# A change to a kernel

A Trainium2 kernel in raw Bass. Each change is traced through the code before it is run; then its result is given, and at the end why.

## The inputs

From the reference program:

~~~python
kernel_name = 'mk_seq_postln_d2_jaxref_r8_0f54eb'
~~~

The reference program's inputs, by name, type and shape:

~~~text
L0_attn_x: float32 [1, 2048, 128]
L0_attn_W_dkv: float32 [128, 32]
L0_attn_W_uk: float32 [32, 512]
L0_attn_W_uv: float32 [32, 512]
L0_attn_W_dq: float32 [128, 64]
L0_attn_W_uq: float32 [64, 512]
L0_attn_W_qr: float32 [64, 256]
L0_attn_W_kr: float32 [128, 32]
L0_attn_W_out: float32 [512, 128]
L0_attn_idx_wq: float32 [128, 256]
L0_attn_idx_wk: float32 [128, 64]
L0_attn_idx_w: float32 [4]
L0_attn_raw_delta: float32 [16]
L0_ffn_w_router: float32 [128, 32]
L0_ffn_w_gate: float32 [32, 128, 128]
L0_ffn_w_up: float32 [32, 128, 128]
L0_ffn_w_down: float32 [32, 128, 128]
L1_attn_gate_W: float32 [1152, 128]
L1_attn_value_W: float32 [128, 128]
L1_attn_gamma: float32 [128]
L1_attn_beta: float32 [128]
L1_ffn_Wg: float32 [8, 128]
L1_ffn_W1: float32 [8, 128, 88]
L1_ffn_W3: float32 [8, 128, 88]
L1_ffn_W2: float32 [8, 88, 128]
L1_ffn_Ws1: float32 [128, 176]
L1_ffn_Ws3: float32 [128, 176]
L1_ffn_Ws2: float32 [176, 128]
~~~

## The kernel

This version passes the check below. Parts that the changes do not touch are left out, as marked.

~~~python
from contextlib import ExitStack
import numpy as np
import concourse.bass as bass
from concourse import mybir
F32 = mybir.dt.float32
BF16 = mybir.dt.bfloat16
F16 = mybir.dt.float16
U32 = mybir.dt.uint32
ALU = mybir.AluOpType
ACT = mybir.ActivationFunctionType
P = 128
L = 2048
D = 128
NT = L // P
CKV, CQ = 32, 64
NH, DH, DR = 8, 64, 32
HALF = DR // 2
NIH = 4
KTS, LW = 96, 64
NSEL = KTS - LW
SCALE = (DH + DR) ** -0.5
ROPE_BASE = 10000.0
QB = 16
NB = P // QB
GPB = 4
NG = NB * GPB
WIN = QB + LW
# ... lines 28 to 32 left out
NSLOT = E0 * C0
EG = 4
NEG = E0 // EG
NXB = 4
NEW = 5
ONE_HOT = (1, 2, 4)
KTM = max(ONE_HOT, default=0) + 1
KW = 3 * DR
GW = GPB * KW
RING_G, RING_X = 21, 3
RING = RING_G + RING_X
NVS, NOH = 7, 6
# ... lines 45 to 47 left out
SHIFTS = (0, -32, -16, -4, -1, 1, 4, 16, 32)
NGATE = len(SHIFTS)
ROLL = 32
E1, H1 = 8, 88
HID = (E1 + 2) * H1
NHB = -(-HID // P)
HLAST = HID - P * (NHB - 1)
BLOCKS = (NHB - 1,) + tuple(range(NHB - 1))
WR = 32
CH = 512
NCH = L // CH
TPC = CH // P
LN_EPS = 1e-5
# ... lines 61 to 77 left out
def index_plan():
# ... lines 79 to 93 left out
    def lay(level):
        plan, done_at, top_end, n, left = {}, {0: N0}, {0: N0}, N0 + 2, 0.0
        for item in items:
            m = chunk_base(item[1]) + item[2]
            first = N0
            if item[0] == "sum":
                first = done_at[m - 1] + 2 if n >= -6 else done_at[m - 2] + 2 if m >= 2 else N0
            if item[0] == "sum" and item[2] == 0 and item[1] >= 2:
                first = max(first, top_end[item[1] - 2] + 3)
# ... lines 103 to 120 left out
    for t in range(2, NT):
        for c in range(chunks_of(t)):
            m = chunk_base(t) + c
            last = done_at[m] - 2
            first = max(last - 1, done_at[m - 2] if m >= 2 else N0, done_at[m - 1] - 2 if m >= 1 else N0)
# ... lines 126 to 131 left out
C_ID = 0
# ... lines 133 to 144 left out
def shape_constants():
# ... lines 146 to 153 left out
    first = np.broadcast_to(w[None, :] < LW, (P, WIN))
    for base, loc in ((C_MASK, local), (C_MASK0, first)):
# ... lines 156 to 178 left out
def program(nc, dram, out):
    with ExitStack() as ctx:
# ... lines 181 to 185 left out
        val_rows_h = nc.dram_tensor("val_rows", (PAD + L, CKV), F32, kind="Internal")
        val_rows = val_rows_h.ap()
        idx_rows = nc.dram_tensor("idx_rows", (max(len(ONE_HOT), 1), P, NSEL), F16, kind="Internal").ap()
        xslots = nc.dram_tensor("xslots", (NSLOT, D), F32, kind="Internal").ap()
        yslots = nc.dram_tensor("yslots", (NSLOT, D), F32, kind="Internal").ap()
        cst = sb("cst", [P, C_N])
        ident = cst[:, C_ID:C_ID + P]
# ... lines 193 to 219 left out
        G = sb("G", [P, 2 * NG * P])
# ... lines 221 to 231 left out
        SC = sb("SC", [P, 2, L])
        top = sb("top", [P, 4, 8])
        QF = sb("QF", [P, NH, P])
# ... lines 235 to 238 left out
        KT = sb("KT", [P, 2, GPB, P])
        S = sb("S", [P, 2, NS])
        PR = sb("PR", [P, 4, 2 * P])
# ... lines 242 to 244 left out
        OT = ot_region[0:2 * CKV, 0:NH * P].rearrange("p (a h b q) -> p a h b q", a=2, h=NH // 2, b=NB)
# ... lines 246 to 250 left out
        mv = sb("mv", [P, TPC, 2])
# ... lines 252 to 264 left out
        slot_out = sb("slot_out", [P, NT], U32)
# ... lines 266 to 277 left out
        w_value = kiT[:, 0:D]
        w_gates = kiT[:, D:D * (1 + NGATE)]
# ... lines 280 to 294 left out
        psK = ctx.enter_context(nc.psum_tensor("psK", [P, CH], F32))
        psX = ctx.enter_context(nc.psum_tensor("psX", [P, CH], F32))
        psS = [ctx.enter_context(nc.psum_tensor(f"psS{i}", [P, CH], F32)) for i in range(2)]
        psP = ctx.enter_context(nc.psum_tensor("psP", [P, CH], F32))
        psI = [ctx.enter_context(nc.psum_tensor(f"psI{i}", [P, CH], F32)) for i in range(2)]
        psM = ctx.enter_context(nc.psum_tensor("psM", [P, CH], F32))
        PX = psX[:, 0:P]
        PY = psS[1][:, 3 * P:4 * P]
        names = """ld_cst ld_tab ld_x ld_x2 ld_w ld_raw ld_late zeroed zslots kv_mm
# ... lines 304 to 306 left out
            y_mm bn ln_a x1_n x1d x1_t x1_cp lg_mm lg_e rt_a rt cum_mm lg_cp rte plc slots_ready ld_l1
# ... lines 308 to 314 left out
        def load_experts(sp, k):
            for i, w in enumerate(("w_gate", "w_up", "w_down")):
                sp.dma_start(w_ex[k % NEW][:, i, :, :],
                             dram[w][EG * k:EG * (k + 1)].rearrange("e h f -> h e f")).then_inc(s_we[k % NEW], 16)
        def rotary_angles(eng, link, tmp, tables):
            cd = dlt[:, 6:7, 0:HALF].to_broadcast([P, NT, HALF])
            sd = dlt[:, 7:8, 0:HALF].to_broadcast([P, NT, HALF])
            for k in tables:
                c, sn = tab[:, 2 * k, :, :], tab[:, 2 * k + 1, :, :]
                for dst, a, b, op in ((2 * k, c, sn, ALU.subtract), (2 * k + 1, sn, c, ALU.add)):
                    link(eng.tensor_tensor(tmp[:, 0, :, :], a, cd, ALU.mult))
                    link(eng.tensor_tensor(tmp[:, 1, :, :], b, sd, ALU.mult))
                    link(eng.tensor_tensor(rot[:, dst, :, :], tmp[:, 0, :, :], tmp[:, 1, :, :], op))
        def proj_banks(c):
            return [psI[0], psI[1], psK, psX] if c == 0 else [psS[1], psP, psK, psX]
        def scatter(pool, t):
            pool.wait_ge(s["slots_ready"], t + 1)
            pool.indirect_dma_start(
                xslots, bass.IndirectOffsetOnAxis(ap=slot_in[:, t:t + 1], axis=0), x1[:, t % 4, :], None,
                bounds_check=NSLOT - 1, oob_is_err=False).then_inc(s_sct[t % 4], 16)
        CHUNKS = L // CH
        ring_block = [n for n in range(NT * NB) if n // NB not in ONE_HOT]
        hot_block = [n for n in range(NT * NB) if n // NB in ONE_HOT]
        again = [(s_ib[i], 16 * len(range(i, len(hot_block), 2))) for i in range(2)]
        again += [(s["v_ld"], 16 * (NT + 4)), (s["ix_w"], 64 * len(ONE_HOT)), (s["ld_w"], 16 * 7), (s["ld_x2"], 16)]
        again += [(s_g[i], 64 * len(range(i, len(ring_block), RING))) for i in range(NCH)]
# ... lines 341 to 347 stand in the diff
                ("Q", Q[:, :, :, :].rearrange("p a q h -> p (a q h)"), (("x3", 2 * CH), ("x3T", 2 * CH))),
                ("OT", ot_region[:, :], (("sl", 2 * CH), ("hd", 2 * CH))),
                ("OT, before", ot_region[:, :], (("hid", 2 * EG * C0), ("sil", 2 * EG * C0))),
                ("KT", KT[:, :, :, :].rearrange("p a g n -> p (a g n)"), (("n1", CH), ("s2", CH))),
                ("QF", QF[:, :, :].rearrange("p h n -> p (h n)"), (("accf", CH), ("res", CH))),
                ("PT", PT[:, :, :].rearrange("p a n -> p (a n)"), (("tmp2", CH),)),
                ("PR", PR[:, :, :].rearrange("p a n -> p (a n)"), (("hd2", CH),)),
                ("V", V[:, :, :, :].rearrange("p a b n -> p (a b n)"), (("wT", CH // 2),))):
# ... lines 356 to 360 left out
        second_sync, second_gpsimd, second_tensor, second_scalar, second_vector = second_part(nc, dram, out, ctx, sem, strips, dict(
            cst=cst, ident=ident, xr=xr, gm=gm, slot_out=slot_out, w_ex=w_ex, s_we=s_we, load_experts=load_experts,
            w_value=w_value, w_gates=w_gates, w_up=w_up, w_down=w_down, gamma=gamma, beta=beta, w_g8=w_g8,
            spread=spread_f.bitcast(BF16), ident16=ident_f.bitcast(BF16),
            xslots=xslots, yslots=yslots, first=s, s_sct=s_sct,
            again=again, banks=[psK, psX, psI[0], psI[1], psS[0], psP, psS[1], psM]))
        with nc.Block() as block:
            @block.sync
            def _(sp):
                sp.dma_start(w_idxk[:, 0:DH], dram["idx_wk"]).then_inc(s["ld_w"], 16)
                sp.dma_start(w_idxk[:, DH:P], dram["idx_wk"]).then_inc(s["ld_w"], 16)
                sp.dma_start(xT[:, 0:CH], dram["xT"][:, 0:CH]).then_inc(s["ld_x"], 16)
# ... lines 373 to 378 left out
                sp.dma_start(xT[:, CH:], dram["xT"][:, CH:]).then_inc(s["ld_x2"], 16)
# ... lines 380 to 411 left out
                for t in range(NT):
# ... lines 413 to 417 left out
                    if t == 0:
                        for b in range(4):
                            sp.dma_start(V[:, 0, b, :], val_rows[PAD:PAD + WIN, :]).then_inc(s["v_ld"], 16)
                        src = bass.AP(val_rows_h, 4 * QB * CKV, [[CKV, WIN], [QB * CKV, NB - 4], [1, CKV]])
                        sp.dma_start(V[:, 0, 4:, :], src).then_inc(s["v_ld"], 16)
                    else:
                        src = bass.AP(val_rows_h, P * t * CKV, [[CKV, WIN], [QB * CKV, NB], [1, CKV]])
                        sp.wait_ge(s["v_ld"], 16 * (4 + t))
                        sp.dma_start(V[:, t % 2, :, :], src).then_inc(s["v_ld"], 16)
# ... lines 427 to 429 left out
                    if t + 1 in ONE_HOT:
                        o = ONE_HOT.index(t + 1)
                        sp.wait_ge(s["idx_ready"], t + 2)
                        to = idx_rows[o].rearrange("(g a) r -> a g r", a=GPB)
                        for a in range(GPB):
                            sp.dma_start(to[a], idx_half[o][32 * a:32 * a + 32, :]).then_inc(s["ix_w"], 16)
# ... lines 436 to 438 left out
                sp.dma_start(w_value, dram["value_W"]).then_inc(s["ld_l1"], 16)
                sp.dma_start(w_gates, dram["gate_W"]).then_inc(s["ld_l1"], 16)
# ... lines 441 to 496 left out
            def _(pe):
                warm_w = cst[:, C_TRI:C_TRI + P // 2].bitcast(BF16)
                warm_x = cst[:, C_TRI:C_TRI + P].bitcast(BF16)[:, None, :].to_broadcast([P, 2, 2 * P])
                def keep_warm(ps, count):
                    for _ in range(count):
                        pe.matmul(ps[:, :].rearrange("p (a n) -> p a n", a=2), warm_w, warm_x, start=True, stop=True,
                                  skip_group_check=True)
                def index_pair(t, u):
                    c, pair = u // 2, u % 2
# ... lines 506 to 527 left out
                for h in range(2):
                    for i in range(8):
                        t = 8 * h + i
                        mm = pe.matmul([psS[0], psM][h][:, 64 * i:64 * i + 64], xT[:, P * t:P * (t + 1)], w_kv[:, :],
# ... lines 532 to 540 left out
                for h in range(NH):
                    mm = pe.matmul(psP[0:CQ, CKV * h:CKV * (h + 1)], w_uqT[:, h, :], w_ukT[:, h, :],
                                   start=True, stop=True, skip_group_check=True)
                mm.then_inc(s["w_mm"], 1)
                for j in range(2):
                    pe.wait_ge(s["w_cp"], 1 + j)
                    for h in range(4):
                        at = CKV * (h % 2)
                        mm = pe.matmul(psP[at:at + CKV, D * (h // 2):D * (h // 2 + 1)], w_uvT[:, 4 * j + h, :],
# ... lines 550 to 561 left out
                def q_transpose(t, j):
# ... lines 563 to 567 left out
                    for h in range(4):
                        mm = pe.transpose(psM[:, P * h:P * (h + 1)], QF[:, 4 * j + h, :], ident)
                    mm.then_inc(s["q_t"], 1)
                def front(n):
# ... lines 572 to 581 left out
                    for j in range(GPB):
                        mm = pe.transpose(psK[0:KW, P * j:P * (j + 1)], ring[ring_order(n) % RING][:, j, :], ident)
                    mm.then_inc(s["k_t"], 1)
                def front_one_hot(n):
# ... lines 586 to 588 left out
                    for kt in range(t + 1):
                        o = hot_tiles(n) + kt
                        pe.wait_ge(s["oh"], o + 1)
                        for part in range(3):
                            mm = pe.matmul(psK[0:KW, :], key_part[part][:, kt, :], one_hot[o % NOH],
# ... lines 594 to 596 left out
                def values_transpose(n):
                    for j in range(GPB):
                        mm = pe.transpose(psS[n % 2][:, 2 * P + CKV * j:2 * P + CKV * (j + 1)], KT[2 * DR:3 * DR, n % 2, j, :],
# ... lines 600 to 628 left out
                def p_transpose(n):
# ... lines 630 to 636 left out
                    for i in range(2):
                        mm = pe.transpose(psP[:, P * i:P * (i + 1)], PR[:, n % 4, P * i:P * (i + 1)], ident)
                    mm.then_inc(s["p_t"], 1)
                def weighted(n):
# ... lines 641 to 650 left out
                    for j in range(GPB):
                        rows = vs[hot_order(n) % NVS][:, j, :] if t in ONE_HOT \
                            else ring[ring_order(n) % RING][:, j, 2 * DR:]
                        mm = pe.matmul(o[:, 32 * j:32 * j + 32], rows,
# ... lines 655 to 657 left out
                def out_project(t):
# ... lines 659 to 661 left out
                    for h in range(NH // 2):
                        mm = pe.matmul(PY, OT[:, t % 2, h, :, :].rearrange("p b q -> p (b q)"), w_vo[:, h, :],
# ... lines 664 to 680 left out
                for n in range(N0, N1):
                    st, b = divmod(n, NB)
# ... lines 683 to 727 left out
            def _(act):
                def relu_pair(t, u):
                    c, pair = u // 2, u % 2
# ... lines 731 to 846 left out
                def o_copy(n):
# ... lines 848 to 851 left out
                    src = psP[0:CKV, 2 * P:3 * P].rearrange("p (q h k) -> p k h q", q=QB, h=NH // 2)
# ... lines 853 to 870 left out
                for n in range(N0, N1):
                    st, b = divmod(n, NB)
# ... lines 873 to 911 left out
            def _(dve):
                def combine(t, c):
                    w = min(CH, keys_of(t) - CH * c)
                    m = chunk_base(t) + c
                    dst = SC[:, t % 2, CH * c:CH * c + w]
# ... lines 917 to 923 left out
                def index_mask(t):
# ... lines 925 to 927 left out
                    dst = SC[:, t % 2, lo:lo + P]
# ... lines 929 to 1011 left out
                def q_rotate(t, part):
                    base = 10 * t
# ... lines 1014 to 1055 left out
                def key_rank(n):
# ... lines 1057 to 1060 left out
                    to = KT[0:KW, n % 2, :, :].rearrange("p g i -> p (g i)").rearrange("p (q r) -> p q r", r=NSEL)
                    src = psK[0:KW, :].rearrange("p (q r) -> p q r", r=NSEL)
                    dve.tensor_tensor(to, src, rank_t[0:KW, None, :].to_broadcast([KW, QB, NSEL]),
                                      ALU.mult).then_inc(s["k_ev"], 1)
                def split_keys():
                    dve.wait_ge(s["zslots"], 64)
                    dve.wait_ge(s["val_out"], 32)
                    src = grow[:, 0:KTM, :]
# ... lines 1069 to 1121 left out
                    dve.tensor_scalar(rsm[:, 0:1], r8[:, 0:1], -1.0, None, ALU.mult).then_inc(s["rt"], 1)
                    dve.max_index(out=r8i[:, :], in_max=r8[:, :], in_values=rlog[:, :]).then_inc(s["rt"], 1)
                    dve.wait_ge(s["rt"], 5 * t + 2)
                    dve.tensor_copy(rsm[:, 2:3], r8i[:, 0:1]).then_inc(s["rt"], 1)
# ... lines 1126 to 1128 left out
                def place(t):
                    dve.wait_ge(s["cum_mm"], t + 1)
                    dve.tensor_tensor(ohsum[:, :], ohsum[:, :], onehot[:, :], ALU.add).then_inc(s["rt"], 1)
# ... lines 1132 to 1142 left out
                    dve.tensor_scalar(rsm[:, 7:8], rsm[:, 4:5], -2.0 * NSLOT, 2.0 * NSLOT - 1.0, ALU.mult,
                                      ALU.add).then_inc(s["plc"], 1)
# ... lines 1145 to 1147 left out
                    dve.tensor_tensor(slot_in[:, t:t + 1], rsm[:, 6:7], rsm[:, 7:8],
                                      ALU.add).then_inc(s["slots_ready"], 1)
                for n in range(N0, N1):
                    st, b = divmod(n, NB)
# ... lines 1152 to 1187 left out
def second_part(nc, dram, out, ctx, sem, m, k):
    cst, ident, xr, gm, w_ex, s_we = k["cst"], k["ident"], k["xr"], k["gm"], k["w_ex"], k["s_we"]
    w_value, w_gates, w_up, w_down = k["w_value"], k["w_gates"], k["w_up"], k["w_down"]
    gamma, beta, w_g8 = k["gamma"], k["beta"], k["w_g8"]
    spread, ident16 = k["spread"], k["ident16"]
    bank = k["banks"]
# ... lines 1194 to 1199 left out
    yg = m["yg"].rearrange("p (t n) -> p t n", t=NT)
    x2 = m["x2"].rearrange("p (t n) -> p t n", t=NT)
    x2T, vT = m["x2T"], m["vT"]
    sig = m["sig"].rearrange("p (a n) -> p a n", a=4)
    acc, tmp = m["acc"], (m["tmp"], m["tmp2"])
    x3 = m["x3"].rearrange("p (a t n) -> p a t n", a=2, t=TPC)
    x3T = m["x3T"].rearrange("p (a n) -> p a n", a=2)
    sl = m["sl"].rearrange("p (a n) -> p a n", a=2)
    hd = [m["hd"][:, 0:CH], m["hd"][:, CH:2 * CH], m["hd2"]]
# ... lines 1209 to 1215 left out
    stt = sb("stt", [P, TPC, 6])
    mv = sb("mv2", [P, TPC, 2])
    rstd = sb("rstd", [P, TPC])
    half = sb("half", [P, TPC])
    lg = sb("lg", [P, TPC, E1])
# ... lines 1221 to 1228 left out
    wsplit = sb("wsplit", [P, TPC, WR], BF16)
    out_rows = out.rearrange("(c t p) d -> c p t d", t=TPC, p=P)
    names = """xbt xbt_cp gate up silu hid y_mm y_cp z ln pool_r x2_n x2_t x2_cp v_mm v_cp wrap
        x2b gt_mm sig prod acc_done o_t lnc lnp x3_t x3_cp lg_mm rt lexp wts h_mm g_mm sl hd root d_mm dacc fin
        halfset wt_mm wt_cp rep hw""".split()
    s = {n: sem("t_" + n) for n in names}
    s_xb, at_xb = zip(*k["again"][0:NXB])
# ... lines 1236 to 1245 stand in the diff
        def load_slots(g):
            if g == 0:
                sp.wait_ge(k["first"]["idx_ready"], NT)
                for i in range(4):
                    sp.wait_ge(k["s_sct"][i], 16 * NT // 4)
            if g >= NXB:
                sp.wait_ge(s["xbt"], g - NXB + 1)
# ... lines 1253 to 1262 left out
        for c in range(NCH):
            sp.wait_ge(s["fin"], c + 1)
            sp.dma_start(out_rows[c], res).then_inc(s_out[c % 2], 16)
            sp.wait_ge(s_out[c % 2], 16 * (c // 2 + 1))
    def second_gpsimd(pool):
        pool.memset(half[:, :], -0.5).then_inc(s["halfset"], 1)
        pool.wait_ge(s["halfset"], 1)
        pool.memset(wsplit[:, :, 3 * E1:3 * E1 + 1], 1.0).then_inc(s["halfset"], 1)
# ... lines 1271 to 1294 stand in the diff
                root(seen)
            if j + 1 < NCH:
                c = j + 1
                seen += 8
                root(seen)
                pool.wait_ge(s["lnc"], 8 * c + 4)
                pool.tensor_tensor(n1, n1, gamma[:, None, :].to_broadcast([P, TPC, D]),
                                   ALU.mult).then_inc(s["lnp"], 1)
# ... lines 1303 to 1310 stand in the diff
        def keep_warm(ps, count):
            for _ in range(count):
                pe.matmul(ps[:, :].rearrange("p (a n) -> p a n", a=2), warm_w, warm_x, start=True, stop=True,
                          skip_group_check=True)
        expert_gate, expert_linear = (bank[2], bank[6]), (bank[3], bank[7])
        def expert_transpose(g):
# ... lines 1317 to 1319 left out
            for e in range(EG):
                mm = pe.transpose(bank[g % 2][:, C0 * e:C0 * (e + 1)], xb[0:C0, g % NXB, e, :],
                                  ident[0:C0, 0:C0])
            mm.then_inc(s["xbt"], 1)
        def expert_up(g):
# ... lines 1325 to 1328 left out
            for e in range(EG):
                mm = pe.matmul(expert_gate[g % 2][:, C0 * e:C0 * (e + 1)], w_ex[g % NEW][:, 0, e, :],
                               xbT[:, g % 2, C0 * e:C0 * (e + 1)], start=True, stop=True, skip_group_check=True)
            mm.then_inc(s["gate"], 1)
            if g >= 2:
                pe.wait_ge(s["hid"], g - 1)
            for e in range(EG):
                mm = pe.matmul(expert_linear[g % 2][:, C0 * e:C0 * (e + 1)], w_ex[g % NEW][:, 1, e, :],
                               xbT[:, g % 2, C0 * e:C0 * (e + 1)], start=True, stop=True, skip_group_check=True)
            mm.then_inc(s["up"], 1)
        def expert_down(g):
# ... lines 1340 to 1342 left out
            for e in range(EG):
                mm = pe.matmul(bank[4 + g % 2][0:C0, D * e:D * (e + 1)], hid[:, g % 2, C0 * e:C0 * (e + 1)],
                               w_ex[g % NEW][:, 2, e, :], start=True, stop=True, skip_group_check=True)
            mm.then_inc(s["y_mm"], 1)
        keep_warm(bank[0], 24)
        expert_transpose(0)
        for g in range(NEG):
            if g + 1 < NEG:
                expert_transpose(g + 1)
            expert_up(g)
# ... lines 1353 to 1385 stand in the diff
            if c == 0:
                keep_warm(bank[0], 16)
            pe.wait_ge(s["acc_done"], (NGATE - 1) * (c + 1))
            for t in range(TPC):
                mm = pe.transpose(bank[0][:, P * t:P * (t + 1)], acc[:, P * t:P * (t + 1)], ident)
# ... lines 1391 to 1397 stand in the diff
            mm.then_inc(s["x3_t"], 1)
        def route_logits(c):
            pe.wait_ge(s["x3_cp"], c + 1)
            for t in range(TPC):
                mm = pe.matmul(bank[1][:, E1 * t:E1 * (t + 1)], x3T[:, c % 2, P * t:P * (t + 1)], w_g8,
                               start=True, stop=True, skip_group_check=True)
            mm.then_inc(s["lg_mm"], 1)
        def ffn_up(c, i):
# ... lines 1406 to 1411 stand in the diff
            rows = block_rows(i)
            pe.matmul(bank[2 + 2 * (n % 2)][0:rows, :], w_up[:, 0, block_cols(i)], x3T[:, c % 2, :], start=True,
                      stop=True).then_inc(s["h_mm"], 1)
            pe.matmul(bank[3 + 2 * (n % 2)][0:rows, :], w_up[:, 1, block_cols(i)], x3T[:, c % 2, :], start=True,
                      stop=True).then_inc(s["g_mm"], 1)
        def weights_transpose(c):
# ... lines 1418 to 1420 left out
            if c + 1 < NCH:
                pe.wait_ge(s["sig"], NGATE * (c + 2))
            for t in range(TPC):
                mm = pe.matmul(bank[1][0:WR, P * t:P * (t + 1)], wsplit[:, t, :], ident16,
                               start=True, stop=True, skip_group_check=True)
            mm.then_inc(s["wt_mm"], 1)
# ... lines 1427 to 1432 stand in the diff
                      stop=True).then_inc(s["rep"], 1)
        def ffn_down(c, i):
            n = NHB * c + i
# ... lines 1436 to 1442 stand in the diff
            for t in range(TPC):
                mm = pe.matmul(bank[6][:, D * t:D * (t + 1)], hd[n % 3][0:rows, P * t:P * (t + 1)],
# ... lines 1445 to 1467 stand in the diff
                        route_logits(j + 1)
    def second_scalar(act):
        def expert_silu(g):
            act.wait_ge(s["gate"], g + 1)
            if g >= 2:
                act.wait_ge(s["hid"], g - 1)
            act.activation(sil[:, g % 2, :], (bank[2], bank[6])[g % 2][:, 0:GC], ACT.Silu).then_inc(s["silu"], 1)
        def expert_store(g):
# ... lines 1476 to 1478 left out
            act.activation(yb[0:C0, g % 2, :, :].rearrange("p e n -> p (e n)"), bank[4 + g % 2][0:C0, :],
                           ACT.Copy).then_inc(s["y_cp"], 1)
            act.wait_ge(s["y_cp"], g + 1)
            act.dma_start(k["yslots"][GC * g:GC * (g + 1), :].rearrange("(e c) d -> c e d", c=C0),
                          yb[0:C0, g % 2, :, :]).then_inc(s_yst[g % 2], 16)
        for g in range(NEG):
            expert_silu(g)
# ... lines 1486 to 1534 stand in the diff
    def second_vector(dve):
        def expert_copy(g):
            dve.wait_ge(s["xbt"], g + 1)
            if g >= 2:
                dve.wait_ge(s["up"], g - 1)
            dve.tensor_copy(xbT[:, g % 2, :], bank[g % 2][:, 0:GC]).then_inc(s["xbt_cp"], 1)
        expert_copy(0)
        for g in range(NEG):
            if g + 1 < NEG:
                expert_copy(g + 1)
            dve.wait_ge(s["silu"], g + 1)
            dve.wait_ge(s["up"], g + 1)
            if g >= 2:
# ... lines 1548 to 1574 stand in the diff
            for i in range(TPC):
                dve.bn_stats(out=stt[:, i, :], in_=src(i)).then_inc(s["ln"], 1)
                lnn[0] += 1
            for i in range(TPC):
                dve.wait_ge(s["ln"], lnn[0] - TPC + i + 1)
                dve.bn_aggr(out=mv[:, i, :], in_=stt[:, i, :]).then_inc(s["ln"], 1)
            lnn[0] += TPC
        def wait_root():
            pooln[0] += 2
# ... lines 1584 to 1595 stand in the diff
                if g >= 3:
                    dve.wait_ge(s["acc_done"], (NGATE - 1) * c + g - 2)
                dve.tensor_tensor(tmp[g % 2], v, sig[:, n % 4, :], ALU.mult).then_inc(s["prod"], 1)
        def mix(c, g):
            base = NGATE * c
            dve.wait_ge(s["prod"], base + g + 1)
            if g >= 2:
                dve.wait_ge(s["acc_done"], (NGATE - 1) * c + g - 1)
            dve.tensor_tensor(acc, acc, tmp[g % 2], ALU.add).then_inc(s["acc_done"], 1)
        def products(c, first, last):
            for g in range(first, last):
                product(c, g)
                if g >= 2:
                    mix(c, g - 1)
            if last == NGATE:
                mix(c, NGATE - 1)
        def norm1(c):
            statistics(lambda i: bank[0][:, P * i:P * (i + 1)], lambda: dve.wait_ge(s["o_t"], c + 1))
        def norm2(c):
            wait_root()
            for i in range(TPC):
                dve.tensor_scalar(n1[:, i, :], bank[0][:, P * i:P * (i + 1)], mv[:, i, 0:1], rstd[:, i:i + 1],
                                  ALU.subtract, ALU.mult).then_inc(s["lnc"], 1)
        def norm2_statistics(c):
            statistics(lambda i: s2[:, i, :], lambda: dve.wait_ge(s["lnp"], 2 * (c + 1)))
        def norm3(c):
            wait_root()
            for i in range(TPC):
                dve.tensor_scalar(x3[:, c % 2, i, :], s2[:, i, :], mv[:, i, 0:1], rstd[:, i:i + 1],
                                  ALU.subtract, ALU.mult).then_inc(s["lnc"], 1)
        def route_max(c):
            b = 14 * c
            dve.wait_ge(s["lg_mm"], c + 1)
            l4 = bank[1][:, 0:TPC * E1].rearrange("p (t e) -> p t e", t=TPC)
            dve.tensor_reduce(lmax[:, :], l4, mybir.AxisListType.X, ALU.max).then_inc(s["rt"], 1)
            dve.wait_ge(s["rt"], b + 1)
            dve.tensor_tensor(lg[:, :, :], l4, lmax[:, :, None].to_broadcast([P, TPC, E1]),
                              ALU.subtract).then_inc(s["rt"], 1)
        def route_top(c):
            b = 14 * c
            dve.wait_ge(s["lexp"], c + 1)
            dve.tensor_reduce(lsum[:, :], lg[:, :, :], mybir.AxisListType.X, ALU.add).then_inc(s["rt"], 1)
            dve.wait_ge(s["rt"], b + 3)
            dve.reciprocal(lsum[:, :], lsum[:, :]).then_inc(s["rt"], 1)
            dve.wait_ge(s["rt"], b + 4)
            dve.tensor_tensor(lg[:, :, :], lg[:, :, :], lsum[:, :, None].to_broadcast([P, TPC, E1]),
                              ALU.mult).then_inc(s["rt"], 1)
            dve.wait_ge(s["rt"], b + 5)
            for i in range(TPC):
                ins = dve.max(out=t8[:, i, :], in_=lg[:, i, :])
            ins.then_inc(s["rt"], 1)
            dve.wait_ge(s["rt"], b + 6)
            for i in range(TPC):
                ins = dve.max_index(out=t8i[:, i, :], in_max=t8[:, i, :], in_values=lg[:, i, :])
            ins.then_inc(s["rt"], 1)
            dve.wait_ge(s["rt"], b + 7)
            dve.tensor_copy(t8f[:, :, :], t8i[:, :, :]).then_inc(s["rt"], 1)
        def route_weights(c):
            b = 14 * c
            dve.tensor_tensor(den[:, 0, :], t8[:, :, 0], t8[:, :, 1], ALU.add).then_inc(s["rt"], 1)
            dve.wait_ge(s["rt"], b + 9)
            dve.tensor_scalar(den[:, 0, :], den[:, 0, :], SUM_EPS, None, ALU.add).then_inc(s["rt"], 1)
            iota = cst[:, None, C_IOTA:C_IOTA + E1].to_broadcast([P, TPC, E1])
            for i in range(2):
                dve.tensor_tensor(oh[:, i, :, :], iota, t8f[:, :, i:i + 1].to_broadcast([P, TPC, E1]),
                                  ALU.is_equal).then_inc(s["rt"], 1)
            dve.wait_ge(s["rt"], b + 12)
            dve.reciprocal(den[:, 1, :], den[:, 0, :]).then_inc(s["rt"], 1)
# ... lines 1664 to 1666 left out
            ins.then_inc(s["rt"], 1)
            dve.wait_ge(s["rt"], b + 14)
            dve.tensor_tensor(oh[:, 0, :, :], oh[:, 0, :, :], oh[:, 1, :, :], ALU.add).then_inc(s["wts"], 1)
# ... lines 1670 to 1675 left out
            dve.tensor_tensor(wt[:, 0, :, :], oh[:, 0, :, :], den[:, 1, :, None].to_broadcast([P, TPC, E1]),
                              ALU.mult).then_inc(s["wts"], 1)
# ... lines 1678 to 1681 left out
            dve.tensor_tensor(wt[:, 1, :, :], wt[:, 0, :, :], parts[0], ALU.subtract).then_inc(s["wts"], 1)
# ... lines 1683 to 1685 left out
            dve.tensor_tensor(oh[:, 1, :, :], wt[:, 1, :, :], parts[1], ALU.subtract).then_inc(s["wts"], 1)
            dve.wait_ge(s["wts"], b + 6)
            dve.tensor_copy(parts[2], oh[:, 1, :, :]).then_inc(s["wts"], 1)
        def hidden(c, i):
            n = NHB * c + i
            rows = block_rows(i)
            dve.wait_ge(s["sl"], n + 1)
# ... lines 1693 to 1695 left out
            dve.tensor_tensor(hd[n % 3][0:rows, :], sl[0:rows, n % 2, :], bank[3 + 2 * (n % 2)][0:rows, :],
                              ALU.mult).then_inc(s["hd"], 1)
        def weigh(c, i):
            n = NHB * c + i
            dve.wait_ge(s["hd"], n + 1)
            dve.wait_ge(s["rep"], (NHB - 1) * c + i)
            dve.tensor_tensor(hd[n % 3][:, :], hd[n % 3][:, :], bank[7][:, :], ALU.mult).then_inc(s["hw"], 1)
        def accumulate(c):
            dve.wait_ge(s["d_mm"], NHB * (c + 1))
            src = bank[6][:, :].rearrange("p (t n) -> p t n", t=TPC)
            if c >= 1:
                dve.wait_ge(s["fin"], c)
            dve.tensor_tensor(accf, src, x3[:, c % 2, :, :], ALU.add).then_inc(s["dacc"], 1)
        def finish_statistics(c):
            statistics(lambda i: accf[:, i, :], lambda: dve.wait_ge(s["dacc"], c + 1))
        def finish(c):
            wait_root()
            if c >= 1:
                dve.wait_ge(s_out[(c - 1) % 2], 16 * ((c - 1) // 2 + 1))
            for i in range(TPC):
# ... lines 1716 to 1733 stand in the diff
                    finish_statistics(j - 1)
                if i == 2 and j >= 1:
                    finish(j - 1)
                if i == NHB and nx:
                    route_max(j + 1)
# ... lines 1739 to 1750 stand in the diff
                        norm2_statistics(j + 1)
                    if i == 5:
                        norm3(j + 1)
        accumulate(NCH - 1)
        finish_statistics(NCH - 1)
        finish(NCH - 1)
    return second_sync, second_gpsimd, second_tensor, second_scalar, second_vector
def kernel(**inputs):
# ... lines 1759 to 1764 left out
    x = a("L0_attn_x").reshape(L, D)
    def heads(w, rows):
        return np.ascontiguousarray(w.reshape(rows, NH, DH).transpose(2, 1, 0))
    def hidden_in(routed, shared):
        return np.concatenate([a(routed).transpose(1, 0, 2).reshape(D, E1 * H1), a(shared)], 1)
    hidden_out = np.concatenate([a("L1_ffn_W2").reshape(E1 * H1, D), a("L1_ffn_Ws2"),
                                 np.zeros((P * NHB - HID, D), np.float32)], 0)
    hidden_out = np.ascontiguousarray(hidden_out.reshape(NHB, P, D).transpose(1, 0, 2))
# ... lines 1773 to 1775 left out
    spread = np.zeros((WR, (NHB - 1) * P), np.float32)
    for col in range((NHB - 1) * P):
# ... lines 1778 to 1782 left out
    arrays = {
# ... lines 1784 to 1787 left out
        "x": np.ascontiguousarray(x.reshape(NT, P, D).transpose(1, 0, 2)),
# ... lines 1789 to 1821 left out
~~~

## The check

Each version is built for the chip and then run in the instruction-level simulator with its race detector on. The run must end, and the outputs must be finite and agree with the reference within bounds. A version can fail by a data race, a semaphore race, a deadlock, NaN or inf, wrong values, a read of memory that it has not written, or a refusal by the build. The simulator fills memory that was never written with NaN and refuses most reads of bytes that still belong to an earlier tile. The race detector takes semaphore waits and drains, with what follows from them, as order. Queue order serves between TensorE's matmuls and transposes, except in the row-tile case below; on another engine it does not order a compute instruction's write after an earlier compute instruction's read, whatever the distance. It also counts as data races, when nothing orders them, two engines on one PSUM bank and 32-partition quadrant, reads included; two matmuls from different row tiles of one tiling mode into one bank and quadrant; and two Pool instructions in which different Q7 cores both read or both write the same 16 partitions, the cores being counted from each operand's start partition. A wait on an engine's compute instruction covers its earlier compute instructions. Most reads of SBUF or PSUM bytes last written under another tensor's name are refused, padding included.

## Change 1, to the kernel above

~~~diff
--- before.py
+++ after.py
@@ -341,7 +341,7 @@
         flat = G[:, :]
         strips = {}
         for region, view, parts in (
-                ("G", flat, (("x2", NT * D), ("x2T", L), ("vT", L + 2 * ROLL), ("acc", CH), ("tmp", CH), ("mvs", 64))),
+                ("G", flat, (("x2", NT * D), ("x2T", L + P), ("vT", L + P + ROLL), ("acc", CH), ("tmp", CH), ("mvs", 64))),
                 ("R", R[:, :, :, :].rearrange("p a h n -> p (a h n)"), (("yg", NT * D), ("sig", 4 * CH))),
                 ("SC", SC[:, :, :].rearrange("p a n -> p (a n)"),
                  (("xb", NXB * EG * D), ("xbT", 2 * EG * C0), ("yb", 2 * EG * D))),
@@ -1236,10 +1236,17 @@
     s_yst, at_yst = zip(*k["again"][NXB:NXB + 2])
     s_yg, at_yg = zip(*k["again"][NXB + 2:NXB + 2 + NCH])
     s_out = [sem(f"t_out{i}") for i in range(2)]
+    stt3 = m["mvs"][:, 0:6 * TPC].rearrange("p (t n) -> p t n", t=TPC)
+    mv3 = m["mvs"][:, 6 * TPC:8 * TPC].rearrange("p (t n) -> p t n", t=TPC)
+    rstd3 = m["mvs"][:, 8 * TPC:9 * TPC]
+    def batch(c):
+        return [(TPC * c + i - 1) % NT for i in range(TPC)]
     def block_rows(i):
         return HLAST if BLOCKS[i] == NHB - 1 else P
     def block_cols(i):
         return slice(P * BLOCKS[i], P * BLOCKS[i] + block_rows(i))
+    turned = (bank[6], bank[7], bank[6], bank[6])
+    valued = (bank[2], bank[3], bank[4], bank[7])
     def gate_bank(n):
         return bank[n % 2 + (2 if n // NGATE == 1 else 0)]
     def second_sync(sp):
@@ -1271,24 +1278,26 @@
         pool.memset(wsplit[:, :, 3 * E1 + 1:], 0.0).then_inc(s["halfset"], 1)
         for i in range(2):
             pool.wait_ge(s_yst[i], at_yst[i] + 16 * NEG // 2)
-        for t in range(NT):
-            pool.indirect_dma_start(yg[:, t, :], None, k["yslots"],
-                                    bass.IndirectOffsetOnAxis(ap=k["slot_out"][:, t:t + 1], axis=0)
-                                    ).then_inc(s_yg[t // TPC], 16)
+        for c in range(NCH):
+            for t in batch(c):
+                pool.indirect_dma_start(yg[:, t, :], None, k["yslots"],
+                                        bass.IndirectOffsetOnAxis(ap=k["slot_out"][:, t:t + 1], axis=0)
+                                        ).then_inc(s_yg[c], 16)
         done = [0]
-        def root(n_stats):
+        def root(n_stats, dst=rstd[:, :], src=mv[:, :, 1]):
             pool.wait_ge(s["ln"], n_stats)
-            pool.tensor_scalar(rstd[:, :], mv[:, :, 1], LN_EPS, None, ALU.add).then_inc(s["pool_r"], 1)
+            pool.tensor_scalar(dst, src, LN_EPS, None, ALU.add).then_inc(s["pool_r"], 1)
             done[0] += 1
             pool.wait_ge(s["pool_r"], done[0])
-            pool.tensor_tensor(rstd[:, :], rstd[:, :], half[:, :], ALU.pow).then_inc(s["pool_r"], 1)
+            pool.tensor_tensor(dst, dst, half[:, :], ALU.pow).then_inc(s["pool_r"], 1)
             done[0] += 1
-        pool.wait_ge(s["x2_t"], NCH)
-        pool.wait_ge(k["first"]["ld_l1"], 16 * 10)
-        for c in range(NCH):
+        def add_beta(c):
+            pool.wait_ge(s["x2_t"], min(c + 2, NCH))
             pool.tensor_tensor(x2[:, TPC * c:TPC * (c + 1), :], x2[:, TPC * c:TPC * (c + 1), :],
                                beta[:, None, :].to_broadcast([P, TPC, D]), ALU.add).then_inc(s["x2b"], 1)
-        seen = 8 * NCH
+        pool.wait_ge(k["first"]["ld_l1"], 16 * 10)
+        add_beta(0)
+        seen = 8 * (NCH - 1)
         for j in range(-1, NCH + 1):
             if j >= 1:
                 seen += 8
@@ -1303,8 +1312,14 @@
                 pool.wait_ge(s["lnp"], 2 * c + 1)
                 pool.wait_ge(s["x2b"], c + 1)
                 pool.tensor_tensor(s2, n1, x2[:, TPC * c:TPC * (c + 1), :], ALU.add).then_inc(s["lnp"], 1)
+                if c == 0:
+                    seen += 8
                 seen += 8
                 root(seen)
+                if c == 0:
+                    root(seen - 8, rstd3, mv3[:, :, 1])
+                    for later in range(1, NCH):
+                        add_beta(later)
     def second_tensor(pe):
         warm_w = cst[:, C_TRI:C_TRI + P // 2].bitcast(BF16)
         warm_x = cst[:, C_TRI:C_TRI + P].bitcast(BF16)[:, None, :].to_broadcast([P, 2, 2 * P])
@@ -1353,33 +1368,37 @@
             if g >= 1:
                 expert_down(g - 1)
         expert_down(NEG - 1)
-        for c in range(NCH):
-            keep_warm(bank[2], 60 if c == 0 else 16)
+        def x2_transpose(c):
             pe.wait_ge(s["x2_n"], TPC * (c + 1))
             if c >= 2:
-                pe.wait_ge(s["x2_cp"], c - 1)
-            for t in range(TPC):
-                mm = pe.transpose(bank[c % 2][:, P * t:P * (t + 1)], x2[:, TPC * c + t, :], ident)
+                pe.wait_ge(s["x2_cp"], c)
+            for i, t in enumerate(batch(c)):
+                mm = pe.transpose(turned[c][:, P * i:P * (i + 1)], x2[:, t, :], ident)
             mm.then_inc(s["x2_t"], 1)
+        def value(c):
+            pe.wait_ge(s["x2_cp"], c + 1)
+            pe.matmul(valued[c][:, :], w_value, x2T[:, CH * c:CH * (c + 1)], start=True,
+                      stop=True).then_inc(s["v_mm"], 1)
+        for c in range(2):
+            keep_warm(bank[5], 60 if c == 0 else 16)
+            x2_transpose(c)
         pe.wait_ge(k["first"]["ld_l1"], 16 * 10)
-        for c in range(NCH):
-            pe.wait_ge(s["x2_cp"], c + 1)
-            pe.matmul(bank[2 + c][:, :], w_value, x2T[:, CH * c:CH * (c + 1)], start=True,
-                      stop=True).then_inc(s["v_mm"], 1)
+        for c in range(2):
+            value(c)
         def gates(c):
             for g in range(NGATE):
                 n = NGATE * c + g
-                if n == 0:
-                    pe.wait_ge(s["x2_cp"], NCH)
+                if g == 0 and c < NCH - 1:
+                    pe.wait_ge(s["x2_cp"], c + 2)
                 if n >= 2:
                     pe.wait_ge(s["sig"], n - 1)
                 if g == 0 and c == 1:
-                    pe.wait_ge(s["v_cp"], NCH)
+                    pe.wait_ge(s["v_cp"], 2)
                 if g == 0 and c >= 2:
                     pe.wait_ge(s["x3_cp"], c)
                     pe.wait_ge(s["rt"], 14 * c - 12)
                     pe.wait_ge(s["wt_cp"], c - 1)
-                pe.matmul(gate_bank(n)[:, :], w_gates[:, D * g:D * (g + 1)], x2T[:, CH * c:CH * (c + 1)],
+                pe.matmul(gate_bank(n)[:, :], w_gates[:, D * g:D * (g + 1)], x2T[:, P + CH * c:P + CH * (c + 1)],
                           start=True, stop=True).then_inc(s["gt_mm"], 1)
         def mixed_transpose(c):
             pe.wait_ge(s["sig"], NGATE * (c + 1))
@@ -1391,7 +1410,7 @@
             mm.then_inc(s["o_t"], 1)
         def x3_transpose(c):
             if c == 0:
-                keep_warm(bank[1], 30)
+                keep_warm(bank[1], 12)
             pe.wait_ge(s["lnc"], 8 * (c + 1))
             for t in range(TPC):
                 mm = pe.transpose(bank[0][:, P * t:P * (t + 1)], x3[:, c % 2, t, :], ident)
@@ -1406,6 +1425,8 @@
             n = NHB * c + i
             if n == 0:
                 pe.wait_ge(s["sig"], 2 * NGATE)
+            if n == 1:
+                pe.wait_ge(s["v_cp"], 3)
             if n >= 2:
                 pe.wait_ge(s["sl"], n - 1)
                 pe.wait_ge(s["hd"], n - 1)
@@ -1427,6 +1448,8 @@
         def weights_spread(c, i):
             m_ = (NHB - 1) * c + i - 1
             pe.wait_ge(s["wt_cp"], c + 1)
+            if m_ == 0:
+                pe.wait_ge(s["v_cp"], NCH)
             if m_ >= 1:
                 pe.wait_ge(s["hw"], m_)
             pe.matmul(bank[7][:, :], spread[:, P * BLOCKS[i]:P * (BLOCKS[i] + 1)], wT, start=True,
@@ -1436,7 +1459,9 @@
             rows = block_rows(i)
             if i == 0:
                 pe.wait_ge(s["hd"], n + 1)
-                if c >= 1:
+                if c == 0:
+                    pe.wait_ge(s["x2_cp"], NCH)
+                else:
                     pe.wait_ge(s["dacc"], c)
             else:
                 pe.wait_ge(s["hw"], (NHB - 1) * c + i)
@@ -1445,23 +1470,31 @@
                                w_down[0:rows, BLOCKS[i], :], start=(i == 0 and t == 0), stop=(i == NHB - 1),
                                skip_group_check=True)
             mm.then_inc(s["d_mm"], 1)
-        for j in range(-1, NCH):
-            if j != 0 and j + 1 < NCH:
+        gates(0)
+        x2_transpose(2)
+        value(2)
+        mixed_transpose(0)
+        gates(1)
+        x3_transpose(0)
+        x2_transpose(3)
+        route_logits(0)
+        for j in range(NCH):
+            if j >= 1 and j + 1 < NCH:
                 gates(j + 1)
             for i in range(NHB + 2):
-                if j >= 0 and i < NHB:
+                if i < NHB:
                     ffn_up(j, i)
-                if j >= 0 and i == 2:
+                if j == 0 and i == 0:
+                    value(3)
+                if i == 2:
                     weights_transpose(j)
-                if j >= 0 and 2 <= i <= NHB:
+                if 2 <= i <= NHB:
                     weights_spread(j, i - 1)
-                if j >= 0 and i >= 2:
+                if i >= 2:
                     ffn_down(j, i - 2)
                 if j + 1 < NCH:
                     if i == 1:
                         mixed_transpose(j + 1)
-                        if j < 0:
-                            gates(1)
                     if i == 6:
                         x3_transpose(j + 1)
                     if i == 7:
@@ -1486,49 +1519,73 @@
             if g >= 1:
                 expert_store(g - 1)
         expert_store(NEG - 1)
-        act.preload_act_table_set("natural_log_exp_and_others")
-        for c in range(NCH):
+        def x2_root(c):
             act.wait_ge(s["ln"], 8 * (c + 1))
             if c >= 1:
                 act.wait_ge(s["x2_n"], TPC * c)
             act.activation(rstd[:, :], mv[:, :, 1], ACT.Ln, bias=cst[:, C_EPS:C_EPS + 1]).then_inc(s["root"], 1)
             act.wait_ge(s["root"], 2 * c + 1)
             act.activation(rstd[:, :], rstd[:, :], ACT.Exp, scale=-0.5).then_inc(s["root"], 1)
+        def x2_copy(c):
             act.wait_ge(s["x2_t"], c + 1)
-            act.activation(x2T[:, CH * c:CH * (c + 1)], bank[c % 2][:, :], ACT.Copy).then_inc(s["x2_cp"], 1)
+            if c == 0:
+                act.activation(x2T[:, L:L + P], turned[c][:, 0:P], ACT.Copy)
+            act.activation(x2T[:, CH * c:CH * (c + 1)], turned[c][:, :], ACT.Copy).then_inc(s["x2_cp"], 1)
+        def value_copy(c):
+            act.wait_ge(s["v_mm"], c + 1)
+            act.activation(vT[:, CH * c:CH * (c + 1)], valued[c][:, :], ACT.Copy).then_inc(s["v_cp"], 1)
+        def x3_copy(c):
+            act.wait_ge(s["x3_t"], c + 1)
+            act.activation(x3T[:, c % 2, :], bank[0][:, :], ACT.Copy).then_inc(s["x3_cp"], 1)
+        def gate(c, g):
+            n = NGATE * c + g
+            act.wait_ge(s["gt_mm"], n + 1)
+            if n >= 4:
+                act.wait_ge(s["prod"], n - 3)
+            act.activation(sig[:, n % 4, :], gate_bank(n)[:, :], ACT.Sigmoid).then_inc(s["sig"], 1)
+        act.preload_act_table_set("natural_log_exp_and_others")
+        x2_root(0)
+        x2_copy(0)
+        x2_root(1)
+        x2_copy(1)
+        value_copy(0)
+        x2_root(2)
         act.preload_act_table_set("sigmoid_and_others")
-        for c in range(NCH):
-            act.wait_ge(s["v_mm"], c + 1)
-            act.activation(vT[:, ROLL + CH * c:ROLL + CH * (c + 1)], bank[2 + c][:, :],
-                           ACT.Copy).then_inc(s["v_cp"], 1)
-        act.wait_ge(s["v_cp"], NCH)
-        act.activation(vT[:, 0:ROLL], vT[:, L:L + ROLL], ACT.Copy).then_inc(s["wrap"], 1)
-        act.activation(vT[:, ROLL + L:], vT[:, ROLL:2 * ROLL], ACT.Copy).then_inc(s["wrap"], 1)
-        for j in range(-1, NCH):
-            for c in ((0, 1) if j < 0 else (j + 1,) if 0 < j < NCH - 1 else ()):
+        value_copy(1)
+        for g in range(NGATE):
+            gate(0, g)
+        x2_copy(2)
+        value_copy(2)
+        for g in range(NGATE - 1):
+            gate(1, g)
+        x3_copy(0)
+        gate(1, NGATE - 1)
+        x2_copy(3)
+        act.wait_ge(s["rt"], 2)
+        act.activation(lg[:, :, :], lg[:, :, :], ACT.Exp).then_inc(s["lexp"], 1)
+        for j in range(NCH):
+            if 0 < j < NCH - 1:
                 for g in range(NGATE):
-                    n = NGATE * c + g
-                    act.wait_ge(s["gt_mm"], n + 1)
-                    if n >= 4:
-                        act.wait_ge(s["prod"], n - 3)
-                    act.activation(sig[:, n % 4, :], gate_bank(n)[:, :], ACT.Sigmoid).then_inc(s["sig"], 1)
+                    gate(j + 1, g)
             for i in range(NHB):
-                if j >= 0 and i == 3:
+                if i == 3:
                     act.wait_ge(s["wt_mm"], j + 1)
                     if j >= 1:
                         act.wait_ge(s["rep"], (NHB - 1) * j)
                     act.activation(wT, bank[1][0:WR, :], ACT.Copy).then_inc(s["wt_cp"], 1)
-                if j >= 0:
-                    n = NHB * j + i
-                    rows = block_rows(i)
-                    act.wait_ge(s["h_mm"], n + 1)
-                    if n >= 2:
-                        act.wait_ge(s["hd"], n - 1)
-                    act.activation(sl[0:rows, n % 2, :], bank[2 + 2 * (n % 2)][0:rows, :],
-                                   ACT.Silu).then_inc(s["sl"], 1)
+                n = NHB * j + i
+                rows = block_rows(i)
+                act.wait_ge(s["h_mm"], n + 1)
+                if n >= 2:
+                    act.wait_ge(s["hd"], n - 1)
+                act.activation(sl[0:rows, n % 2, :], bank[2 + 2 * (n % 2)][0:rows, :],
+                               ACT.Silu).then_inc(s["sl"], 1)
+                if n == 0:
+                    value_copy(3)
+                    act.wait_ge(s["v_cp"], 1)
+                    act.activation(vT[:, L:], vT[:, 0:P + ROLL], ACT.Copy).then_inc(s["wrap"], 1)
                 if j + 1 < NCH and i == NHB - 1:
-                    act.wait_ge(s["x3_t"], j + 2)
-                    act.activation(x3T[:, (j + 1) % 2, :], bank[0][:, :], ACT.Copy).then_inc(s["x3_cp"], 1)
+                    x3_copy(j + 1)
             if j + 1 < NCH:
                 act.wait_ge(s["rt"], 14 * (j + 1) + 2)
                 act.activation(lg[:, :, :], lg[:, :, :], ACT.Exp).then_inc(s["lexp"], 1)
@@ -1548,27 +1605,30 @@
                 dve.wait_ge(s["y_mm"], g - 1)
             dve.tensor_tensor(hid[:, g % 2, :], sil[:, g % 2, :], (bank[3], bank[7])[g % 2][:, 0:GC],
                               ALU.mult).then_inc(s["hid"], 1)
-        for c in range(NCH):
+        def x2_sums(c):
             dve.wait_ge(s_yg[c], at_yg[c] + 16 * TPC)
-            for i in range(TPC):
-                t = TPC * c + i
+            for t in batch(c):
                 dve.scalar_tensor_tensor(out=yg[:, t, :], in0=yg[:, t, :], scalar=gm[:, t:t + 1],
                                          in1=xr[:, t, :], op0=ALU.mult, op1=ALU.add).then_inc(s["z"], 1)
+        def x2_statistics(c, base, st, to):
+            for i, t in enumerate(batch(c)):
+                dve.wait_ge(s["z"], TPC * c + i + 1)
+                if i == 0 and 1 <= c < NCH - 1:
+                    dve.wait_ge(s["x2_n"], TPC * c)
+                dve.bn_stats(out=st[:, i, :], in_=yg[:, t, :]).then_inc(s["ln"], 1)
             for i in range(TPC):
-                t = TPC * c + i
-                dve.wait_ge(s["z"], t + 1)
-                if c >= 1 and i == 0:
-                    dve.wait_ge(s["x2_n"], TPC * c)
-                dve.bn_stats(out=stt[:, i, :], in_=yg[:, t, :]).then_inc(s["ln"], 1)
-            for i in range(TPC):
-                dve.wait_ge(s["ln"], 8 * c + i + 1)
-                dve.bn_aggr(out=mv[:, i, :], in_=stt[:, i, :]).then_inc(s["ln"], 1)
+                dve.wait_ge(s["ln"], base + i + 1)
+                dve.bn_aggr(out=to[:, i, :], in_=st[:, i, :]).then_inc(s["ln"], 1)
+        def x2_rows(c, ms, r):
+            for i, t in enumerate(batch(c)):
+                dve.tensor_scalar(x2[:, t, :], yg[:, t, :], ms[:, i, 0:1], r[:, i:i + 1], ALU.subtract,
+                                  ALU.mult).then_inc(s["x2_n"], 1)
+        for c in range(NCH - 1):
+            x2_sums(c)
+            x2_statistics(c, 8 * c, stt, mv)
             dve.wait_ge(s["root"], 2 * (c + 1))
-            for i in range(TPC):
-                t = TPC * c + i
-                dve.tensor_scalar(x2[:, t, :], yg[:, t, :], mv[:, i, 0:1], rstd[:, i:i + 1], ALU.subtract,
-                                  ALU.mult).then_inc(s["x2_n"], 1)
-        lnn = [8 * NCH]
+            x2_rows(c, mv, rstd)
+        lnn = [8 * (NCH - 1)]
         pooln = [0]
         def statistics(src, after):
             after()
@@ -1584,12 +1644,13 @@
             dve.wait_ge(s["pool_r"], pooln[0])
         def product(c, g):
             n = NGATE * c + g
-            v = vT[:, ROLL + SHIFTS[g] + CH * c:ROLL + SHIFTS[g] + CH * (c + 1)]
+            v = vT[:, P + SHIFTS[g] + CH * c:P + SHIFTS[g] + CH * (c + 1)]
             dve.wait_ge(s["sig"], n + 1)
             if g == 0:
-                if c == 0:
-                    dve.wait_ge(s["wrap"], 2)
-                else:
+                dve.wait_ge(s["v_cp"], min(c + 2, NCH))
+                if c == NCH - 1:
+                    dve.wait_ge(s["wrap"], 1)
+                if c >= 1:
                     dve.wait_ge(s["o_t"], c)
                 dve.tensor_tensor(acc, v, sig[:, n % 4, :], ALU.mult).then_inc(s["prod"], 1)
             else:
@@ -1716,18 +1777,37 @@
                 ins = dve.tensor_scalar(res[:, i, :], accf[:, i, :], mv[:, i, 0:1], rstd[:, i:i + 1],
                                         ALU.subtract, ALU.mult)
             ins.then_inc(s["fin"], 1)
-        for j in range(-1, NCH):
+        products(0, 0, NGATE)
+        norm1(0)
+        x2_sums(3)
+        products(1, 0, 1)
+        norm2(0)
+        x2_statistics(3, lnn[0], stt3, mv3)
+        lnn[0] += 8
+        products(1, 1, 3)
+        norm2_statistics(0)
+        products(1, 3, 4)
+        norm3(0)
+        products(1, 4, 5)
+        wait_root()
+        x2_rows(3, mv3, rstd3)
+        products(1, 5, 6)
+        route_max(0)
+        products(1, 6, 8)
+        for j in range(NCH):
             nx = j + 1 < NCH
-            if nx and j != 0:
+            if nx and j >= 1:
                 products(j + 1, 0, NGATE)
             for i in range(NHB + 1):
-                if j >= 0 and i < NHB:
+                if i < NHB:
                     hidden(j, i)
-                if j >= 0 and i >= 2:
+                if i >= 2:
                     weigh(j, i - 1)
-                if i == 0 and j >= 0:
+                if i == 0:
                     route_top(j)
-                if i == 1 and j >= 0:
+                    if j == 0:
+                        products(1, 8, NGATE)
+                if i == 1:
                     route_weights(j)
                 if i == 1 and j >= 1:
                     accumulate(j - 1)
@@ -1739,12 +1819,6 @@
                 if nx:
                     if i == 2:
                         norm1(j + 1)
-                    if j < 0 and i in (2, 3, 4):
-                        pair = {2: 0, 3: 1, 4: 2}[i]
-                        if i > 2:
-                            (norm2 if i == 3 else norm2_statistics)(0)
-                        products(1, 3 * pair, 3 * pair + 3)
-                        continue
                     if i == 3:
                         norm2(j + 1)
                     if i == 4:
~~~

### Trace

1. The diff in order.
- Strips: `x2T` becomes L+P, `vT` becomes L+P+ROLL; `mvs` keeps 64.
- New views `stt3`, `mv3`, `rstd3` on `mvs`; `batch(c)`; bank tuples `turned` (6,7,6,6) and `valued` (2,3,4,7).
- Pool: gathers follow `batch`; `root` takes dst/src; `add_beta` is split; the `seen` counts change.
- PE: `x2_transpose`, `value`; `keep_warm` moves from `bank[2]` to `bank[5]`; gate waits change, and the `x2T` offset becomes P.
- PE: `x3_transpose` warms 12 instead of 30; new waits in `ffn_up`, `weights_spread`, `ffn_down`; the j=-1 trip is unrolled.
- ACT: helpers and a new order; `wrap` becomes one copy. DVE: `x2_sums`, `x2_statistics`, `x2_rows`, and a new prologue.

2. Space and indices. G holds 2·NG·P = 2·32·128 = 8192 columns. The parts sum to 2048+2176+2208+512+512+64 = 7520, so they fit. `mvs` uses 24+8+4 = 36 of its 64. `batch(0)` = [15,0,1,2], `batch(1)` = [3..6], `batch(2)` = [7..10], `batch(3)` = [11..14], so column 128 of `x2T` is tile 0. Gates for c=3 read `x2T` columns 1664 to 2176, where 2048 to 2176 is the extra copy of tile 15 from `turned[0][:,0:P]`. Products for c=3 at shift +32 read `vT` up to 2208, exactly its end, filled by `vT[:, L:] <- vT[:, 0:P+ROLL]`. At c=0, shift -32, the start is column 96, inside tile 15. The roll is right.

3. Gather counts: each `s_yg[c]` gets 4·16 and `x2_sums(c)` waits for `at_yg[c] + 16*TPC`. `z` reaches 4c+i+1 in the same order. These agree.

4. `ln` and `pool_r`. DVE raises `ln` to 24 in three batches, 32 by `norm1(0)`, 40 by `x2_statistics(3, 32, ...)`, 48 by `norm2_statistics(0)`. Pool calls root(32), root(48), then root(40, rstd3). DVE's `wait_root` values are 2, 4, 6, in that order for `norm2`, `norm3` and `x2_rows(3)`. `norm1(1)` gives 56 and Pool's j=0 trip expects 56. Does `norm1(0)` overwrite `mv` while `x2_rows(2)` may still be reading? It waits `o_t` 1, and PE passed `x2_n` 12 in `x2_transpose(2)` before `mixed_transpose(0)`. Closed.

5. `add_beta`. Tiles 0..3 need batches 0 and 1 transposed: `x2_t` 2. Tiles 4..7 need 3; 8..11 and 12..15 need 4. `min(c+2, NCH)` gives these. Can Pool stall in `add_beta(2)` before serving `x2_rows(3)`? Root 40 is issued first, so DVE, then PE's `x2_transpose(3)`, go on. No cycle.

6. Expert phase to x2 phase, on PE. The last printed lines are `expert_down(NEG - 1)`, then two definitions, then `keep_warm(bank[5], 60 ...)`, and only then `x2_transpose(0)` with its `pe.wait_ge(s["x2_n"], 4)`. Which bank did the last down projection write? `bank[4 + g % 2][0:C0, D*e:D*(e+1)]`. The waits `at_yst[i] + 16 * NEG // 2`, the same for both parities, say NEG is even, so g = NEG-1 is odd and the bank is 5.

7. Who reads bank 5 then? ACT's `expert_store(NEG - 1)`: `act.activation(yb[0:C0, g % 2, ...], bank[4 + g % 2][0:C0, :], ACT.Copy)`, raising `y_cp` to NEG. It has to follow the matmuls that raise `y_mm` to NEG, since it copies their output. Does PE wait for that copy before the warm matmuls? `expert_down` ends at `mm.then_inc(s["y_mm"], 1)`, and `keep_warm` contains only `pe.matmul` calls. Any wait inside `expert_down(NEG-1)` sits ahead of its own matmuls, so it cannot be for `y_cp` = NEG without a deadlock. Nothing holds the warm matmuls.

8. What do they touch? `warm_w` is 64 fp32 columns bitcast to 128 bf16 columns, so all 128 partitions are written; `ps[:, :]` as 2×256 covers 512 columns, the whole bank. With `start=True` they replace the expert outputs. The Trainium skill's PSUM page says the chip does not arbitrate a TensorE write against a ScalarE read on one bank and quadrant: it raises `PSUM_COLLISION` and the reader mostly gets wrong data. Earlier code warmed `bank[2]`; its last user here is the gate of g = NEG-2 (even), read by `expert_silu(NEG-2)`. On ACT that precedes `expert_silu(NEG-1)`, a different bank and older work than the final store. The move to bank 5 places the writes on the output just produced.

9. Could NEG being odd rescue it? Then bank 5 is last written by g = NEG-2, and ACT runs `expert_silu(NEG-1)` before `expert_store(NEG-2)`, so a wait on `hid` does not cover that store either; only a left-out `y_cp` wait could. The printed counts favour even, where no hidden line inside the function helps.

10. Remaining places. The second `keep_warm(bank[5], 16)` follows `x2_n` 4, which depends on gathers after all `s_yst` stores, hence after `y_cp` NEG; closed. `turned[0]` is bank 6: last silu and linear readers lie before the same chain; closed. `x2_transpose(2)` waits `x2_cp` 2, `x2_transpose(3)` waits 3, for bank 6. `value(2)` in bank 4 is read by `value_copy(2)`; `ffn_up` n=1 waits `v_cp` 3. `value(3)` in bank 7 is closed by `v_cp` 4 before the first spread. `ffn_down` i=0 waits `x2_cp` 4 before bank 6.

11. Forecast: the rotated batches and the counters hold. The fault met first is PE's warm-up write of bank 5 against ACT's last `expert_store` read of it, unordered on every schedule. The detector should report a data race; spoiled values would be its consequence.

Verdict before the run: it fails with a data race (chance of passing: 5 in 100).

### Result

The version failed with a data race.

~~~text
PsumBankConflict: PSUM bank conflict (core 0): Activation READ(psP) and the earlier PE WRITE(psP) both use PSUM bank 4, partitions 0-31, and nothing orders them: the earlier instruction is PE instruction #3438 and engine Activation is only synchronized with PE instructions through #3418.
Prior Instruction I-7176 :  PE Matmult out=[dt.float32@psP_set:[[512, 128], [1, 512]]] in=[dt.bfloat16@cst_set+1600:[[2252, 128], [0, 2], [1, 256]], dt.bfloat16@cst_set+1600:[[2252, 128], [1, 128]]] start_tensor_calc=True stop_tensor_calc=True tile_size=(128, 128) tile_position=(0, 0) 
Current Instruction I-10610 : ACT Activation wait:S[s_ld_x2]>=64 out=[dt.float32@SC_set+3200:[[4096, 80], [1, 512]]] in=[dt.float32@psP_set:[[512, 80], [1, 512]], 0, 1, 0] func=ActivationFunctionType.Copy  update:S[t_y_cp]++1
~~~

## Trying a fix

Steps 6 to 8 found this. `psP` is `bank[5]`, PSUM bank 4 in the message; the `t_y_cp` copy of 80 partitions is the last `expert_store`, and #3438 writes `cst_set+1600` products through `keep_warm(bank[5], ...)`. A repair needs a bank without an open reader, as `bank[2]` was before.

~~~diff
--- before.py
+++ after.py
@@ -1381,5 +1381,5 @@
                       stop=True).then_inc(s["v_mm"], 1)
         for c in range(2):
-            keep_warm(bank[5], 60 if c == 0 else 16)
+            keep_warm(bank[2], 60 if c == 0 else 16)
             x2_transpose(c)
         pe.wait_ge(k["first"]["ld_l1"], 16 * 10)
~~~

The passing version warmed `bank[2]` at the same place after `expert_down(NEG - 1)`, so its expert readers were already ordered there. Both new warm-ups precede `value(0)`, the next writer of `bank[2]`, on PE, and no engine reads the bank between them. `bank[5]` is next written by `ffn_up`, long after the last store. No count or space changes. What remains is a second fault in the reordered prologue that this one hid; the printed waits show none. Chance of passing: 85 in 100.

The patched version passed the check.

The run confirms that the warm-up write of `bank[5]` was the fault and that `bank[2]` has no open reader there; the patched version was not run on a chip. The patch cures the fault by taking the writes off the copied bank. It adds no wait and gives up only the choice of `bank[5]`. Another bank was not the only possible repair: a TensorE wait for `y_cp` to reach NEG before the first warm-up would also order the pair (not run). That its readers "were already ordered there" rests on the earlier pass and likely on a left-out wait in `expert_down`.

## Why change 1 failed

A TensorE write that reuses a PSUM bank and quadrant and the engine that copies out the last result there must be ordered; where the write overwrites that result, the copy must be ordered ahead of it. The message and the check state this for bank and quadrant; the Trainium skill's PSUM page gives the collision on a chip. There an early warm matmul would also destroy the result outright (not run). Before the change, the warm-up wrote a gate bank, whose readers finish ahead of the last down projection.

The trace in hindsight. The forecast was right. Steps 6 to 8 decided it. Step 10 has one false detail: "`turned[0]` is bank 6: last silu and linear readers". Bank 6 is only `expert_gate[1]` in the expert phase; the odd linear output is in bank 7, so bank 6 has a silu reader alone. Its conclusion stands.

Step 6 inferred an even NEG from a wait count, since NEG's value is not printed; step 9 covered the other case. The message's wait of `s_ld_x2` at 64 fits an odd last group: that semaphore is `s_yst[1]`, starts at 16 and has counted three odd stores, which makes g = 7. Step 7 reasoned about left-out waits in `expert_down`, and the message agrees that none orders the pair. The pass of the patched version supports the closures of steps 2 to 5, on the simulator only.

To carry over. When warm-up matmuls are moved to another PSUM bank, find the last result written there and check that a wait, or what follows from one, orders TensorE after every engine that reads it, because the warm-up overwrites the whole bank.
